# Reordering of the attention pipeline: probability transposes one pair earlier, new order at the batch seam, start-up PSUM banks, and the zero fill of the padded queries

A Trainium2 kernel in raw Bass, reviewed for correctness before it was run.

## The reference

~~~python
import numpy as np
import jax
import jax.numpy as jnp
def _softmax(x, axis=-1):
    return jax.nn.softmax(x, axis=axis)
def _gelu(x):
    return jax.nn.gelu(x, approximate=True)
def _silu(x):
    return jax.nn.silu(x)
def _sigmoid(x):
    return jax.nn.sigmoid(x)
def _layernorm(x, axis=-1, eps=1e-05):
    m = jnp.mean(x, axis=axis, keepdims=True)
    v = jnp.var(x, axis=axis, keepdims=True)
    return (x - m) / jnp.sqrt(v + eps)
def _scatter_add(tgt, idx, src, axis=0):
    return tgt.at[idx].add(src)
def _segment_sum(src, seg, n):
    return jax.ops.segment_sum(src, seg, n)
kernel_name = 'mk_flamingo_gated_d1_seqx_r8_866368'
def setup_inputs(seed: int=0):
    np.random.seed(seed)
    _w = jnp.asarray
    def _rec_inputs():
        import jax
        import jax.numpy as jnp
        _rk = jax.random.key(seed)
        x = -0.0002928 + 1 * jax.random.normal(jax.random.fold_in(_rk, 1), (8, 256, 128), jnp.float32)
        _lenS = 256 - jax.random.randint(jax.random.fold_in(_rk, 7), (8,), 0, max(1, 256 // 4) + 1, jnp.int32)
        _lenS2 = 1601 - jax.random.randint(jax.random.fold_in(_rk, 8), (8,), 0, max(1, 1601 // 4) + 1, jnp.int32)
        _ctx_1024P = jax.random.normal(jax.random.fold_in(_rk, 11), (8, 16, 128), jnp.float32)
        _ctx_1024c = jax.random.dirichlet(jax.random.fold_in(_rk, 511), 0.3 * jnp.ones((16,), jnp.float32), (8, 1601))
        _ctx_1024t = jnp.einsum('bsk,bkd->bsd', _ctx_1024c, _ctx_1024P)
        _ctx_1024t = _ctx_1024t * jax.lax.rsqrt(jnp.mean(jnp.square(_ctx_1024t)) + 1e-12) * 0.953939
        ctx_1024 = -1.39393e-06 + 0.999914 * (_ctx_1024t + 0.3 * jax.random.normal(jax.random.fold_in(_rk, 611), (8, 1601, 128), jnp.float32))
        _validS = jnp.arange(256)[None, :] < _lenS[:, None]
        _validS2 = jnp.arange(1601)[None, :] < _lenS2[:, None]
        _causal = jnp.tril(jnp.ones((256, 256), dtype=bool))
        mask_BxS2_bf0 = jnp.logical_not(jnp.ones((8, 1601), dtype=bool))
        _g = jax.random.normal(jax.random.fold_in(_rk, 9001), (2, 1), jnp.float32)
        _g = jnp.sign(_g) * jnp.maximum(jnp.abs(_g), 1.0) + (_g == 0) * 1.0
        g_xattn = _g[0]
        g_ffn = _g[1]
        return (x, ctx_1024, mask_BxS2_bf0, g_xattn, g_ffn)
    x, ctx_1024, mask_BxS2_bf0, g_xattn, g_ffn = _rec_inputs()
    def _L0_xattn_setup():
        import jax, jax.numpy as jnp
        import numpy as np
        B, S, D = (2, 256, 128)
        H, DK, DV = (16, 64, 64)
        NEG_INF = -1e+30
        key = jax.random.key(seed)
        ks = jax.random.split(key, 12)
        s = 0.02
        return {'queries': jax.random.normal(ks[0], (B, S, D), jnp.float32), 'keys': jax.random.normal(ks[1], (B, S, D), jnp.float32), 'values': jax.random.normal(ks[2], (B, S, D), jnp.float32), 'mask': jnp.zeros((B, S), dtype=bool), 'Wq': jax.random.normal(ks[3], (D, H * DK), jnp.float32) * s, 'bq': jnp.zeros((H * DK,), jnp.float32), 'Wk': jax.random.normal(ks[4], (D, H * DK), jnp.float32) * s, 'bk': jnp.zeros((H * DK,), jnp.float32), 'Wv': jax.random.normal(ks[5], (D, H * DV), jnp.float32) * s, 'bv': jnp.zeros((H * DV,), jnp.float32), 'Wo': jax.random.normal(ks[6], (H * DV, D), jnp.float32) * s, 'bo': jnp.zeros((D,), jnp.float32)}
    _L0_xattn_all = _L0_xattn_setup()
    _L0_xattn_in = {k: v for k, v in _L0_xattn_all.items() if k in ('Wq', 'bq', 'Wk', 'bk', 'Wv', 'bv', 'Wo', 'bo')}
    del _L0_xattn_all
    def _L0_ffn_setup():
        import jax, jax.numpy as jnp
        import numpy as np
        E, D, H = (8, 128, 512)
        B, S = (4, 512)
        TEMPERATURE = 1.0
        key = jax.random.key(seed)
        ks = jax.random.split(key, 7)
        sc = 0.02
        return {'x': jax.random.normal(ks[0], (B, S, D), dtype=jnp.float32), 'W1': jax.random.normal(ks[1], (E, D, H), dtype=jnp.float32) * sc, 'b1': jax.random.normal(ks[2], (E, H), dtype=jnp.float32) * sc, 'W2': jax.random.normal(ks[3], (E, H, D), dtype=jnp.float32) * sc, 'b2': jax.random.normal(ks[4], (E, D), dtype=jnp.float32) * sc, 'Wr': jax.random.normal(ks[5], (D, E), dtype=jnp.float32) * sc, 'br': jax.random.normal(ks[6], (E,), dtype=jnp.float32) * sc}
    _L0_ffn_all = _L0_ffn_setup()
    _L0_ffn_in = {k: v for k, v in _L0_ffn_all.items() if k in ('W1', 'b1', 'W2', 'b2', 'Wr', 'br')}
    del _L0_ffn_all
    return {'x': x, 'ctx_1024': ctx_1024, 'mask_BxS2_bf0': mask_BxS2_bf0, 'g_xattn': g_xattn, 'g_ffn': g_ffn, 'L0_xattn_Wq': _L0_xattn_in['Wq'], 'L0_xattn_bq': _L0_xattn_in['bq'], 'L0_xattn_Wk': _L0_xattn_in['Wk'], 'L0_xattn_bk': _L0_xattn_in['bk'], 'L0_xattn_Wv': _L0_xattn_in['Wv'], 'L0_xattn_bv': _L0_xattn_in['bv'], 'L0_xattn_Wo': _L0_xattn_in['Wo'], 'L0_xattn_bo': _L0_xattn_in['bo'], 'L0_ffn_W1': _L0_ffn_in['W1'], 'L0_ffn_b1': _L0_ffn_in['b1'], 'L0_ffn_W2': _L0_ffn_in['W2'], 'L0_ffn_b2': _L0_ffn_in['b2'], 'L0_ffn_Wr': _L0_ffn_in['Wr'], 'L0_ffn_br': _L0_ffn_in['br']}
def reference(x, ctx_1024, mask_BxS2_bf0, g_xattn, g_ffn, L0_xattn_Wq, L0_xattn_bq, L0_xattn_Wk, L0_xattn_bk, L0_xattn_Wv, L0_xattn_bv, L0_xattn_Wo, L0_xattn_bo, L0_ffn_W1, L0_ffn_b1, L0_ffn_W2, L0_ffn_b2, L0_ffn_Wr, L0_ffn_br):
    import jax
    import jax.numpy as jnp
    def _L0_xattn_ref(queries, keys, values, mask, Wq, bq, Wk, bk, Wv, bv, Wo, bo):
        import jax, jax.numpy as jnp
        import numpy as np
        B, S, D = (2, 256, 128)
        H, DK, DV = (16, 64, 64)
        NEG_INF = -1e+30
        b, sq, _ = queries.shape
        sk = keys.shape[1]
        q = (queries @ Wq + bq).reshape(b, sq, H, DK).transpose(0, 2, 1, 3)
        k = (keys @ Wk + bk).reshape(b, sk, H, DK).transpose(0, 2, 1, 3)
        v = (values @ Wv + bv).reshape(b, sk, H, DV).transpose(0, 2, 1, 3)
        scores = jnp.einsum('bhqd,bhkd->bhqk', q, k) / jnp.sqrt(jnp.float32(DK))
        scores = jnp.where(mask[:, None, None, :], NEG_INF, scores)
        causal = jnp.triu(jnp.ones((sq, sk), dtype=bool), k=1)
        scores = jnp.where(causal[None, None], NEG_INF, scores)
        attn = jax.nn.softmax(scores, axis=-1)
        out = jnp.einsum('bhqk,bhkd->bhqd', attn, v)
        out = out.transpose(0, 2, 1, 3).reshape(b, sq, H * DV)
        return out @ Wo + bo
    def _L0_ffn_ref(x, W1, b1, W2, b2, Wr, br):
        import jax, jax.numpy as jnp
        import numpy as np
        E, D, H = (8, 128, 512)
        B, S = (4, 512)
        TEMPERATURE = 1.0
        routing_logits = (x @ Wr + br) / TEMPERATURE
        routing_probs = jax.nn.softmax(routing_logits, axis=-1)
        indices = jnp.argmax(routing_probs, axis=-1)
        out = jnp.zeros_like(x)
        num_experts = W1.shape[0]
        for i in range(num_experts):
            mask = (indices == i).astype(x.dtype)[..., None]
            xi = x * mask
            h = jax.nn.relu(xi @ W1[i] + b1[i])
            out = out + (h @ W2[i] + b2[i])
        return out
    x = x + jnp.tanh(g_xattn[0]) * _L0_xattn_ref(_layernorm(x, axis=-1), ctx_1024, ctx_1024, mask_BxS2_bf0, L0_xattn_Wq, L0_xattn_bq, L0_xattn_Wk, L0_xattn_bk, L0_xattn_Wv, L0_xattn_bv, L0_xattn_Wo, L0_xattn_bo)
    x = x + jnp.tanh(g_ffn[0]) * _L0_ffn_ref(_layernorm(x, axis=-1), L0_ffn_W1, L0_ffn_b1, L0_ffn_W2, L0_ffn_b2, L0_ffn_Wr, L0_ffn_br)
    return x
_drawn_inputs = setup_inputs
def setup_inputs(seed=0):
    import zlib
    import numpy as np
    out = dict(_drawn_inputs(seed))
    spreads = {'L0_xattn_bq': (0.0, 0.8),
     'L0_xattn_bk': (0.0, 0.8),
     'L0_xattn_bv': (0.0, 0.1),
     'L0_xattn_bo': (0.0, 0.1)}
    factors = {'L0_xattn_Wq': 8.0, 'L0_xattn_Wk': 8.0, 'L0_ffn_b1': 3.915, 'L0_ffn_br': 2.689}
    for name, (base, spread) in spreads.items():
        noise = np.random.default_rng([zlib.crc32(name.encode()), seed]).standard_normal(out[name].shape)
        drawn = base * np.exp(spread * noise) if base else spread * noise
        out[name] = jnp.asarray(drawn.astype(out[name].dtype))
    for name, factor in factors.items():
        out[name] = (out[name] * factor).astype(out[name].dtype)
    return out
~~~

## The kernel before

This version passed the check below.

Parts that the change does not touch are left out, as marked.

~~~python
import concourse.bass as bass
from concourse import mybir
from contextlib import ExitStack
fp32 = mybir.dt.float32
bf16 = mybir.dt.bfloat16
i32 = mybir.dt.int32
u32 = mybir.dt.uint32
u8 = mybir.dt.uint8
ALU = mybir.AluOpType
ACT = mybir.ActivationFunctionType
AX = mybir.AxisListType
P = 128
B, S, D = 8, 256, 128
SK = 1601
H, DK = 16, 64
E, F = 8, 512
QT = S // P
NT = B * QT
PAIRS = H // 2
FC = F // P
W3 = 3 * P
AHEAD = 3
SLOTS = 8
TSLOTS = 4
SCALE = DK ** -0.5
MASKED = -1e30 / SCALE
FLOOR = 5e29
EPS = 1e-5
RS_MAGIC = float(0x5F3759DF)
TAIL = SK - (SK // P) * P
FULL = SK // P
CAP = B * S + 3 * P
PADS = QT + 1
PADROW = E * CAP
ROW = 2 * D + 1
MT = (B * S + E * (P - 1)) // P
RING = 8
NTILES = (MT + RING - 1) // RING * RING
NOBODY = 1 << 20
# ... lines 40 to 54 left out
def wait(engine, sem, value):
    if not isinstance(value, int) or value > 0:
        engine.wait_ge(sem, value)
def flamingo_layer(nc, x, ctx_in, mask, g_attn, g_ffn, wq, bq, wk, bk, wv, bv, wo, bo, w1, b1, w2, b2, wr, br, out):
    ctx = ExitStack()
    with ctx:
        def sb(name, shape, dt=fp32):
            return ctx.enter_context(nc.sbuf_tensor(name, shape, dt))
        def pb(name):
            return ctx.enter_context(nc.psum_tensor(name, [P, 512], fp32))
        def sem(name):
            return ctx.enter_context(nc.semaphore(name))
        sorted_rows = nc.dram_tensor("sorted_rows", (PADROW + P, ROW), fp32, kind="Internal").ap()
# ... lines 68 to 72 left out
        xT, cT = in_T[:, 0:S], in_T[:, S:2 * S]
        q_pad = sb("q_pad", [P, H, S])
        k_T = sb("k_T", [P, PAIRS, S])
        v_nat = sb("v_nat", [P, QT, H * DK])
        o_T = sb("o_T", [P, PAIRS, S])
        masked = sb("masked", [P, 2, W3])
        prob = sb("prob", [P, SLOTS, W3])
        prob_T = sb("prob_T", [P, TSLOTS, W3])
        neg_max = sb("neg_max", [P, SLOTS, QT])
        row_sum = sb("row_sum", [P, SLOTS, QT])
        row_fix = sb("row_fix", [P, SLOTS, QT])
        row_inv = sb("row_inv", [P, SLOTS, QT])
        causal = sb("causal", [P, W3])
        mask_now = sb("mask_now", [P, W3])
# ... lines 87 to 91 left out
        mean_y = sb("mean_y", [B, D])
        wq_s = sb("wq_s", [P, H * DK])
        wk_s = sb("wk_s", [P, H * DK])
        wv_s = sb("wv_s", [P, H * DK])
        wo_s = sb("wo_s", [P, PAIRS, D])
        B1_AT, W2_AT = F, F + FC
        SEL_AT = W2_AT + FC * D
        PACK = SEL_AT + P
# ... lines 100 to 103 left out
        NB = 3 * PAIRS + E * FC
# ... lines 105 to 121 left out
        CTXR = 4
# ... lines 123 to 167 left out
        pad_at = sb("pad_at", [1, E], i32)
        b2_s = sb("b2_s", [E, D])
        empty = sb("empty", [E, D])
        rest = sb("rest", [E, D])
        room = ctx_ring[:, :, :, :].rearrange("p r j d -> p (r j d)")
        tile_in = room[:, 0:RING * ROW].rearrange("p (r n) -> p r n", r=RING)
        tile_out = room[:, RING * ROW:RING * (ROW + D)].rearrange("p (r n) -> p r n", r=RING)
        tile_T = sb("tile_T", [P, 2, P])
        w1_now = sb("w1_now", [P, 2, W2_AT])
        W2R = 4
        w2_now = q_pad[:, :, :].rearrange("p h s -> p (h s)")[:, 0:W2R * (PACK - W2_AT)].rearrange(
            "p (r n) -> p r n", r=W2R)
        hidden = sb("hidden", [P, 2, F])
        ps_s = [pb("ps_s0"), pb("ps_s1")]
        ps_t = [pb("ps_t0"), pb("ps_t1")]
        ps_o = pb("ps_o")
        ps_qk = pb("ps_qk")
        ps_v = pb("ps_v")
        ps_w = pb("ps_w")
        ps_lg = ps_w[:, 0:QT * E].rearrange("p (t e) -> p t e", e=E)
        ps_rk = ps_w[:, 0:QT * E].rearrange("p (t e) -> p t e", e=E)
        ps_ct = ps_w[:, QT * E:QT * E + E]
        ps_mean = ps_w[:, 0:B]
        ps_u = ps_w[:, 0:PAIRS * B]
        ps_y = ps_w[0:B, S:S + D]
        qk_banks, v_banks = [ps_qk, ps_t[0]], [ps_v, ps_t[1]]
        ps_x = ps_s
        ps_h = ps_t
        ps_out = [ps_o, ps_w]
        ps_c = ps_v[0:E, 0:D]
        ps_rest = ps_qk[0:E, 0:D]
        ld_x = [sem(f"ld_x{b}") for b in range(2)]
        ld_c = [sem(f"ld_c{b}") for b in range(2)]
        ld_wq, ld_wk, ld_wv, ld_wo = sem("ld_wq"), sem("ld_wk"), sem("ld_wv"), sem("ld_wo")
        ld_bias, ld_small, ld_mask, ld_ffn = sem("ld_bias"), sem("ld_small"), sem("ld_mask"), sem("ld_ffn")
        packs_zero, sel_ready = sem("packs_zero"), sem("sel_ready")
        ld_ring = [sem(f"ld_ring{r}") for r in range(CTXR)]
        ident_ready, const_ready = sem("ident_ready"), sem("const_ready")
        zero_ready, tails_zero = sem("zero_ready"), sem("tails_zero")
        pool_chain, dve_chain = sem("pool_chain"), sem("dve_chain")
        biasT_done, biasT_ready = sem("biasT_done"), sem("biasT_ready")
        tg_ready, tgbo_ready = sem("tg_ready"), sem("tgbo_ready")
        xnorm_ready, ctxnow_ready = sem("xnorm_ready"), sem("ctxnow_ready")
        inT_done, inT_ready = sem("inT_done"), sem("inT_ready")
        qk_done, v_done = sem("qk_done"), sem("v_done")
        qk_kept, qodd_kept, v_kept = sem("qk_kept"), sem("qodd_kept"), sem("v_kept")
        scores_done, max_ready, exp_done = sem("scores_done"), sem("max_ready"), sem("exp_done")
        inv_ready, prob_ready = sem("inv_ready"), sem("prob_ready")
        probT_done, probT_kept = sem("probT_done"), sem("probT_kept")
        pv_done, oT_kept = sem("pv_done"), sem("oT_kept")
        wo_done, x2_ready = sem("wo_done"), sem("x2_ready")
        residual_ready = sem("residual_ready")
# ... lines 220 to 223 left out
        csum_ready, mean_done, mean_kept = sem("csum_ready"), sem("mean_done"), sem("mean_kept")
        u_done, u_kept, y_done, y_kept = sem("u_done"), sem("u_kept"), sem("y_done"), sem("y_kept")
        b1_ready, col_ready = sem("b1_ready"), sem("col_ready")
        empty_done, empty_kept, rest_done, rest_ready = (sem("empty_done"), sem("empty_kept"), sem("rest_done"),
# ... lines 228 to 272 left out
            sp.dma_start(sorted_rows[PADROW:PADROW + P, :], pad_rows[:, 0, :]).then_inc(padded, 16)
            sp.wait_ge(pad_ready, 1)
            for e in range(E):
                at = sp.value_load(pad_at[0:1, e:e + 1], min_val=0, max_val=PADROW - PADS * P)
                sp.dma_start(sorted_rows[bass.ds(at, PADS * P), :].rearrange("(t p) n -> p t n", p=P),
                             pad_rows[:, :, :]).then_inc(padded, 16)
            sp.wait_ge(table_ready, 1)
            for k in range(RING):
                at = sp.value_load(tile_row[0:1, k:k + 1], min_val=0, max_val=PADROW)
                if k == 0:
                    sp.wait_ge(scattered, 16 * NT)
                sp.dma_start(tile_in[:, k], sorted_rows[bass.ds(at, P), :]).then_inc(tile_loaded[k], 16)
            with sp.Fori(1, NTILES // RING) as i:
                for r in range(RING):
                    at = sp.value_load(tile_row[0:1, bass.ds(i * RING + r, 1)], min_val=0, max_val=PADROW)
                    sp.wait_ge(out_stored[r], i * 16)
                    sp.dma_start(tile_in[:, r], sorted_rows[bass.ds(at, P), :]).then_inc(tile_loaded[r], 16)
        @block.gpsimd
        def _(pool):
            g = nc.gpsimd
            n = Count(pool, pool_chain)
            n.up(g.memset(ident[:, :], 0.0))
            n.wait()
            g.affine_select(out=ident[:, :], in_=ident[:, :], compare_op=ALU.not_equal, fill=1.0, base=0,
                            pattern=[[-1, P]], channel_multiplier=1).then_inc(ident_ready, 1)
            n.up(g.memset(causal[:, :], 0.0))
            n.up(g.memset(ones_b[:, :], 1.0))
            n.up(g.memset(ones_f[:, :], 1.0))
            n.up(g.memset(eye[:, :, :], 0.0))
            n.up(g.memset(packs[:, :, SEL_AT:PACK], 0.0))
            n.wait()
            for c0 in (0, 2 * P):
                g.affine_select(out=causal[:, c0:c0 + P], in_=causal[:, c0:c0 + P], compare_op=ALU.is_ge,
                                fill=MASKED, base=0, pattern=[[-1, P]], channel_multiplier=1
                                ).then_inc(const_ready, 1)
            g.affine_select(out=before[:, :], in_=ones_b[:, :], compare_op=ALU.is_gt, fill=0.0, base=0,
                            pattern=[[1, P]], channel_multiplier=-1).then_inc(const_ready, 1)
            g.memset(mean_w[:, :], 1.0 / SK).then_inc(const_ready, 1)
            g.memset(ones_r[:, :], 1.0).then_inc(const_ready, 1)
            g.memset(relu_b1[:, :, :], 0.0).then_inc(const_ready, 1)
            n.up(g.iota(iota_i[:, :], pattern=[[1, 64]], base=0, channel_multiplier=0))
            g.iota(token_ids[:, :], pattern=[[P, NT]], base=0, channel_multiplier=1).then_inc(const_ready, 1)
            n.up(g.memset(pad_rows[:, :, :], 0.0))
            n.wait()
            g.memset(pad_rows[:, :, 2 * D:ROW].bitcast(i32), NOBODY).then_inc(const_ready, 1)
            g.tensor_scalar(e_less[:, :], iota_i[:, 0:E], -1000.0, None, ALU.add).then_inc(const_ready, 1)
            g.tensor_scalar(region[:, :], iota_i[:, 0:E], float(CAP), None, ALU.mult).then_inc(const_ready, 1)
            g.tensor_scalar(next_row[:, :], iota_i[:, 0:E], float(CAP), None, ALU.mult).then_inc(const_ready, 1)
            g.tensor_scalar(tile_f[:, :], iota_i[0:1, 0:NTILES], 1.0, None, ALU.mult).then_inc(const_ready, 1)
            g.tensor_scalar(steps_f[:, :], iota_i[0:1, 0:B * QT], float(P), None, ALU.mult
                            ).then_inc(const_ready, 1)
# ... lines 324 to 357 left out
            def batch(b, first=False, last=False):
                for j in range(PAIRS):
                    if not (last and j >= PAIRS - AHEAD):
                        for h in range(2):
                            normalise(8 * b + j + AHEAD, h, (2 * (j + AHEAD) + h) % SLOTS)
                    if j == 1:
                        if first:
                            pool.wait_ge(tgbo_ready, 1)
                        residual_of(b)
                    if j == 7 and not first:
                        scatter(b - 1)
                    if first and j + 2 < B:
                        sum_context(j + 2)
            for j in range(AHEAD):
# ... lines 372 to 398 left out
        def _(act):
# ... lines 400 to 402 left out
            def context_now(b):
                act.wait_ge(ld_c[0], 16)
                if not isinstance(b, int) or b > 0:
                    act.wait_ge(ld_c[1], 16 * (B - 1))
                wait(act, inT_done, b)
                s.activation(ctx_now[:, :, :], ctx_nat[:, bass.ds(b * QT, QT), :], ACT.Copy
                             ).then_inc(ctxnow_ready, 1)
            def keep_inT(b):
                act.wait_ge(inT_done, b + 1)
                s.activation(in_T[:, :], ps_qk[:, :], ACT.Copy).then_inc(inT_ready, 1)
            def keep_qk(p, j, bank=ps_qk):
                act.wait_ge(qk_done, p + 1)
                s.activation(q_pad[0:DK, 2 * j, :], bank[0:DK, 0:S], ACT.Identity,
                             bias=bias_T[0:DK, j:j + 1]).then_inc(qk_kept, 1)
                act.wait_ge(qodd_kept, p + 1)
                s.activation(k_T[:, j, :], bank[:, S:2 * S], ACT.Identity,
                             bias=bias_T[:, PAIRS + j:PAIRS + j + 1]).then_inc(qk_kept, 1)
            def keep_oT(b, p, j):
                act.wait_ge(pv_done, p + 1)
                wait(act, wo_done, b)
                s.activation(o_T[:, j, :], ps_o[:, 0:S], ACT.Identity,
                             bias=bias_T[:, 2 * PAIRS + j:2 * PAIRS + j + 1]).then_inc(oT_kept, 1)
            def keep_v(p, j, bank=ps_v):
                act.wait_ge(v_done, p + 1)
                s.activation(v_nat[:, :, j * P:(j + 1) * P],
                             bank[:, 0:S].rearrange("p (t n) -> p t n", t=QT), ACT.Copy).then_inc(v_kept, 1)
            def exponential(p, h, slot):
                head = 2 * p + h
                act.wait_ge(max_ready, 2 * head + 2)
                wait(act, probT_done, head + 1 - SLOTS)
                for t, (lo, hi) in enumerate(((0, P), (P, W3))):
                    s.activation(prob[:, slot, lo:hi], masked[:, slot % 2, lo:hi], ACT.Exp,
# ... lines 435 to 438 left out
                s.activation(x2_T[:, :], ps_w[:, S:2 * S], ACT.Copy).then_inc(x2T_kept, 1)
            def batch(b, first=False, last=False):
                for j in range(PAIRS):
                    if j == 0 and not last:
                        context_now(b + 1)
                    if j == 4 and not first:
                        keep_x2T(b - 1)
                    if not (last and j >= PAIRS - AHEAD):
                        for h in range(2):
                            exponential(8 * b + j + AHEAD, h, (2 * (j + AHEAD) + h) % SLOTS)
                    if not last:
                        if j > 0:
                            keep_qk(8 * (b + 1) + j - 1, j - 1)
                            keep_v(8 * (b + 1) + j - 1, j - 1)
                    if first and j == 7:
                        act.wait_ge(u_done, 1)
                        s.activation(u_T[:, :, :], ps_u.rearrange("p (n b) -> p n b", b=B), ACT.Copy
                                     ).then_inc(u_kept, 1)
                    keep_oT(b, 8 * b + j, j)
                    if j == 0 and not last:
                        keep_inT(b + 1)
                    if first and j == 6:
                        act.wait_ge(mean_done, B)
                        s.activation(ctx_mean[:, :], ps_mean, ACT.Copy).then_inc(mean_kept, 1)
                if not last:
                    keep_qk(8 * (b + 1) + 7, 7)
                    keep_v(8 * (b + 1) + 7, 7)
            context_now(0)
            act.wait_ge(biasT_done, 1)
            s.activation(bias_T[:, :], ps_w[:, 0:NB], ACT.Copy).then_inc(biasT_ready, 1)
            keep_inT(0)
            act.wait_ge(biasT_ready, 1)
            act.wait_ge(zero_ready, 2)
            for j in range(PAIRS):
                keep_qk(j, j, qk_banks[j % 2])
                keep_v(j, j, v_banks[j % 2])
                if j == 1:
                    act.wait_ge(ld_small, 16 * 5)
                    s.activation(tg[:, :], gates[:, :], ACT.Tanh).then_inc(tg_ready, 1)
                if 2 <= j < 2 + AHEAD:
                    for h in range(2):
                        exponential(j - 2, h, 2 * (j - 2) + h)
            batch(0, first=True)
            with act.Fori(1, B - 1) as b:
                batch(b)
            batch(B - 1, last=True)
            keep_x2T(B - 1)
            def keep_tileT(tile, r):
                act.wait_ge(tileT_done, tile + 1)
                s.activation(tile_T[:, r % 2, :], ps_x[r % 2][:, 0:P], ACT.Copy).then_inc(tileT_kept, 1)
            def keep_hidden(tile, r):
                act.wait_ge(h_done, tile + 1)
# ... lines 491 to 505 left out
        def _(dve):
# ... lines 507 to 559 left out
            def invert_sums(p, slot):
                wait(dve, prob_ready, 4 * (p + 1) - 2 * SLOTS)
                n.wait()
                v.reciprocal(row_inv[:, slot:slot + 2, :], row_fix[:, slot:slot + 2, :]).then_inc(inv_ready, 1)
            def keep_probT(p, h, slot):
                head = 2 * p + h
                dve.wait_ge(probT_done, head + 1)
                wait(dve, pv_done, p - 1)
                v.tensor_copy(prob_T[:, slot % TSLOTS, :], ps_t[slot % 2][:, 0:W3]).then_inc(probT_kept, 1)
            def keep_qodd(p, j, bank=ps_qk):
                dve.wait_ge(qk_done, p + 1)
                v.tensor_scalar(q_pad[DK:P, 2 * j + 1, :], bank[DK:P, 0:S], bias_T[DK:P, j:j + 1], None, ALU.add
                                ).then_inc(qodd_kept, 1)
            def second_norm(b, step, bank=ps_w):
                a, y, t_ = rs_a[:, 0:QT], rs_y[:, 0:QT], rs_t[:, 0:QT]
# ... lines 575 to 639 left out
                    n.wait()
                    n.up(v.reduce_sum(slot_f[:, :], rank[:, :, :], AX.X))
                elif step == 3:
                    n.wait()
                    v.tensor_copy(slot_i[:, :], slot_f[:, :]).then_inc(slots_ready, 1)
            def between(b, j, at, first):
                if first:
                    return
                here = 6 * j + at
                if 4 <= here < 20:
                    second_norm(b - 1, here - 4)
                if 30 <= here < 36:
                    choose(b - 1, here - 30)
                if 38 <= here < 42:
                    place(b - 1, here - 38)
            def batch(b, first=False, last=False):
                for j in range(PAIRS):
                    p = 8 * b + j
                    ahead = not (last and j >= PAIRS - AHEAD)
                    if j == 0 and not last:
                        normalise_x(b + 1)
                    for h in range(2):
                        if ahead:
                            maximum(p + AHEAD, h, (2 * (j + AHEAD) + h) % SLOTS)
                        between(b, j, 2 * h, first)
                        keep_probT(p, h, (2 * j + h) % SLOTS)
                        between(b, j, 2 * h + 1, first)
                    if not last and j > 0:
                        keep_qodd(8 * (b + 1) + j - 1, j - 1)
                    if ahead:
                        fix_sums(p + AHEAD, 2 * (j + AHEAD) % SLOTS)
                    between(b, j, 4, first)
                    if ahead:
                        invert_sums(p + AHEAD, 2 * (j + AHEAD) % SLOTS)
                    between(b, j, 5, first)
                    if j == PAIRS - AHEAD - 1 and not last:
                        dve.wait_ge(max_ready, 4 * 8 * (b + 1))
                        mask_of(b + 1)
                    if first:
                        if j == 5:
                            n.up(v.tensor_copy(mask_f[:, :], mask_rows[:, :]))
                            n.wait()
                            v.tensor_tensor_scan(blind[:, :], mask_f[:, :], mask_f[:, :], 1.0, ALU.min, ALU.min
                                                 ).then_inc(y_kept, 1)
                        if j == 7:
                            dve.wait_ge(y_done, 1)
                            n.up(v.tensor_copy(mean_y[:, :], ps_y))
                            n.wait()
                            v.tensor_tensor(mean_rows[:, :, :], mean_y[:, None, :].to_broadcast([B, B, D]),
                                            ident[0:B, 0:B, None].to_broadcast([B, B, D]), ALU.mult
                                            ).then_inc(y_kept, 1)
                if not last:
                    keep_qodd(8 * (b + 1) + 7, 7)
            q_v = q_pad[:, :, :].rearrange("p (n two) s -> p n two s", two=2)
            v.memset(q_v[0:DK, :, 1, :], 0.0).then_inc(zero_ready, 1)
            v.memset(q_v[DK:P, :, 0, :], 0.0).then_inc(zero_ready, 1)
            dve.wait_ge(ld_x[0], 16)
            norm_stats(0)
            norm_sums(0)
            norm_scales(0, QT)
            normalise_x(0)
            dve.wait_ge(ld_mask, 16 * 2)
            dve.wait_ge(const_ready, CONSTS)
            mask_of(0)
            dve.wait_ge(biasT_ready, 1)
            dve.wait_ge(zero_ready, 2)
            for j in range(PAIRS):
                keep_qodd(j, j, qk_banks[j % 2])
                if 2 <= j < 2 + AHEAD:
                    for h in range(2):
                        maximum(j - 2, h, 2 * (j - 2) + h)
                if 3 <= j < 3 + AHEAD:
                    fix_sums(j - 3, 2 * (j - 3))
                    invert_sums(j - 3, 2 * (j - 3))
                if j == 1:
                    dve.wait_ge(ld_x[1], 16)
                    norm_stats(1)
                if j > 1:
                    norm_sums(j - 1)
                    norm_stats(j)
            norm_sums(PAIRS - 1)
            norm_scales(QT, NT)
            n.up(v.tensor_scalar(relu_b1[:, :, :], bias_T[:, 3 * PAIRS:NB].rearrange("p (e c) -> p e c", e=E), 0.0, None,
                                 ALU.max))
            v.tensor_copy(packs[:, :, B1_AT:W2_AT], bias_T[:, 3 * PAIRS:NB].rearrange("p (e c) -> p e c", e=E)
                          ).then_inc(b1_ready, 1)
            n.wait()
            v.tensor_tensor(relu_col[:, :, :, :], relu_b1[:, :, :, None].to_broadcast([P, E, FC, E]),
                            eye[:, :, None, :].to_broadcast([P, E, FC, E]), ALU.mult).then_inc(col_ready, 1)
            batch(0, first=True)
            dve.wait_ge(ld_small, 16 * 5)
            dve.wait_ge(const_ready, CONSTS)
            with dve.Fori(1, B - 1) as b:
                n.enter(b - 1, PER_BATCH)
                batch(b)
                n.leave(B - 2)
            batch(B - 1, last=True)
            v.tensor_copy(pad_at[:, :], next_row[0:1, :]).then_inc(pad_ready, 1)
            dve.wait_ge(empty_done, 1)
            n.up(v.tensor_copy(empty[:, :], ps_c))
            n.wait()
            v.tensor_tensor(empty[:, :], empty[:, :], b2_s[:, :], ALU.add).then_inc(empty_kept, 1)
            for step in range(16):
                second_norm(B - 1, step, ps_qk)
            dve.wait_ge(rest_done, 1)
            v.tensor_tensor(rest[:, :], ps_rest, b2_s[:, :], ALU.add).then_inc(rest_ready, 1)
            for step in range(6):
                choose(B - 1, step)
            for step in range(4):
                place(B - 1, step)
            n.up(v.tensor_tensor(count_1[:, :], next_row[0:1, :], region[0:1, :], ALU.subtract))
            n.wait()
            n.up(v.tensor_tensor(full_c[:, :, :], count_1[:, :, None].to_broadcast([1, E, B * QT]),
                                 steps_f[:, None, :].to_broadcast([1, E, B * QT]), ALU.is_gt))
            n.wait()
# ... lines 755 to 816 left out
        def _(pe):
# ... lines 818 to 820 left out
            def input_transposes(b):
                pe.wait_ge(xnorm_ready, 2 * b + 2)
                pe.wait_ge(ctxnow_ready, b + 1)
                wait(pe, qk_kept, 16 * b)
                wait(pe, qodd_kept, 8 * b)
                for t in range(QT):
                    t_.transpose(ps_qk[:, t * P:(t + 1) * P], x_norm[:, t, :], ident[:, :])
                for t in range(QT):
                    last = t_.transpose(ps_qk[:, S + t * P:S + (t + 1) * P], ctx_now[:, t, :], ident[:, :])
                last.then_inc(inT_done, 1)
            def project_qk(b, j, bank=ps_qk, free=None):
                p = 8 * b + j
                if j == 0:
                    pe.wait_ge(inT_ready, b + 1)
                free = p if free is None else free
                wait(pe, qk_kept, 2 * free)
                wait(pe, qodd_kept, free)
                mm(bank[:, 0:S], wq_s[:, j * P:(j + 1) * P], xT)
                mm(bank[:, S:2 * S], wk_s[:, j * P:(j + 1) * P], cT).then_inc(qk_done, 1)
            def project_v(b, j, bank=ps_v, free=None):
                p = 8 * b + j
                wait(pe, v_kept, p if free is None else free)
                for t in range(QT):
                    last = mm(bank[:, t * P:(t + 1) * P], cT[:, t * P:(t + 1) * P], wv_s[:, j * P:(j + 1) * P])
                last.then_inc(v_done, 1)
            def scores(p, j, h):
                head = 2 * p + h
                pe.wait_ge(qk_kept, 2 * p + 2)
                if h == 1:
                    pe.wait_ge(qodd_kept, p + 1)
                wait(pe, max_ready, 2 * (head - 1))
                mm(ps_s[h][:, 0:P], q_pad[:, 2 * j + h, 0:P], k_T[:, j, 0:P])
                mm(ps_s[h][:, P:W3], q_pad[:, 2 * j + h, P:S], k_T[:, j, :]).then_inc(scores_done, 1)
            def transpose_probs(p, h, slot):
                head = 2 * p + h
                pe.wait_ge(prob_ready, 2 * head + 2)
                wait(pe, probT_kept, head - 1)
                for i in range(3):
                    last = t_.transpose(ps_t[slot % 2][:, i * P:(i + 1) * P], prob[:, slot, i * P:(i + 1) * P],
                                        ident[:, :])
                last.then_inc(probT_done, 1)
            def values(p, j):
                pe.wait_ge(probT_kept, 2 * p + 2)
                pe.wait_ge(v_kept, p + 1)
                wait(pe, oT_kept, p)
                for t in range(QT):
                    for h in range(2):
                        slot = (2 * j + h) % TSLOTS
                        last = mm(ps_o[h * DK:(h + 1) * DK, t * P:S],
                                  v_nat[:, t, (2 * j + h) * DK:(2 * j + h + 1) * DK],
                                  prob_T[:, slot, t * S:t * S + S - t * P], start=t == 0, stop=t == QT - 1)
                last.then_inc(pv_done, 1)
            def output_projection(b):
                pe.wait_ge(oT_kept, 8 * b + 8)
                wait(pe, slots_ready, b)
                for t in range(QT):
                    for c in range(PAIRS):
                        mm(ps_w[:, t * P:(t + 1) * P], o_T[:, c, t * P:(t + 1) * P], wo_s[:, c, :],
                           start=c == 0, stop=False)
                    last = mm(ps_w[:, t * P:(t + 1) * P], blind[:, t * P:(t + 1) * P],
                              mean_rows[:, bass.ds(b, 1), :], start=False, stop=True)
                last.then_inc(wo_done, 1)
            def norm_transposes(b):
                pe.wait_ge(rows_ready, 2 * b + 2)
                for t in range(QT):
                    last = t_.transpose(ps_w[:, S + t * P:S + (t + 1) * P], rows[:, t, D:2 * D], ident[:, :])
                last.then_inc(x2T_done, 1)
            def router(b):
                pe.wait_ge(x2T_kept, b + 1)
                for t in range(QT):
                    last = mm(ps_lg[:, t, :], x2_T[:, t * P:(t + 1) * P], wr_s[:, :])
                last.then_inc(logits_done, 1)
            def ranks(b):
                pe.wait_ge(choice_ready, b + 1)
                mm(ps_rk[:, 0, :], before[:, :], choice_b[:, 0, :])
                mm(ps_rk[:, 1, :], before[:, :], choice_b[:, 1, :], stop=False)
                mm(ps_rk[:, 1, :], ones_b[:, :], choice_b[:, 0, :], start=False)
                mm(ps_ct, ones_b[:, :], choice_b[:, 0, :], stop=False)
                mm(ps_ct, ones_b[:, :], choice_b[:, 1, :], start=False).then_inc(rank_done, 1)
            def mean_of(b):
                r = b % CTXR
                pe.wait_ge(csum_ready, b + 1)
                for i in range(3):
# ... lines 904 to 915 left out
            def last_projection(c):
                b = B - 1
                if c == 0:
                    pe.wait_ge(qk_kept, 16 * B)
                    pe.wait_ge(qodd_kept, 8 * B)
                    for t in range(QT):
                        mm(ps_qk[:, t * P:(t + 1) * P], blind[:, t * P:(t + 1) * P], mean_rows[:, b, :], stop=False,
                           loose=True)
                pe.wait_ge(oT_kept, 8 * b + c + 1)
                for t in range(QT):
                    last = mm(ps_qk[:, t * P:(t + 1) * P], o_T[:, c, t * P:(t + 1) * P], wo_s[:, c, :],
                              start=False, stop=c == PAIRS - 1, loose=True)
                if c == PAIRS - 1:
                    last.then_inc(wo_done, 1)
            def empty_product(e):
                if e == 0:
                    pe.wait_ge(b1_ready, 1)
                    pe.wait_ge(col_ready, 1)
                    pe.wait_ge(ld_ffn, 16 * (E + 2))
                    pe.wait_ge(v_kept, 8 * B)
                for c in range(FC):
                    last = mm(ps_c, relu_col[:, e, c, :], w2_s[:, e, c, :], start=e + c == 0,
                              stop=e + c == E + FC - 2)
                if e == E - 1:
                    last.then_inc(empty_done, 1)
            def batch(b, first=False, last=False):
                for j in range(PAIRS):
                    p = 8 * b + j
                    for h in range(2):
                        if not (last and j >= PAIRS - AHEAD):
                            scores(p + AHEAD, (j + AHEAD) % PAIRS, h)
                        if first and j == 0 and h == 0:
                            pe.wait_ge(qk_kept, 16)
                            pe.wait_ge(qodd_kept, 8)
                            pe.wait_ge(v_kept, 8)
                        transpose_probs(p, h, (2 * j + h) % SLOTS)
                    if not last and j > 0:
                        project_qk(b + 1, j - 1)
                        project_v(b + 1, j - 1)
                    if first and j == 0:
                        pe.wait_ge(ld_wo, 16)
                    if first and j < PAIRS - 1:
                        mean_of(j)
                    if first and j == PAIRS - 2:
                        mean_of(PAIRS - 1)
                    if first and j == PAIRS - 1:
                        means_through_wv()
                    if j == 6 and not first:
                        ranks(b - 1)
                    if last:
                        empty_product(j)
                    values(p, j)
                    if last and j > 0:
                        last_projection(j - 1)
                    if j == 0 and not last:
                        input_transposes(b + 1)
                    if j == 3 and not first:
                        norm_transposes(b - 1)
                    if j == 4 and not first:
                        router(b - 1)
                if first:
                    means_through_wo()
                if not last:
                    project_qk(b + 1, 7)
                    project_v(b + 1, 7)
                if first:
                    pe.wait_ge(y_kept, 2)
                if last:
                    last_projection(PAIRS - 1)
                else:
                    output_projection(b)
            pe.wait_ge(ident_ready, 1)
            input_transposes(0)
            pe.wait_ge(ld_bias, 16 * 4)
            t_.transpose(ps_w[:, 0:NB], bias_rows[:, :], ident[0:NB, 0:NB]).then_inc(biasT_done, 1)
            pe.wait_ge(ld_wq, 16)
            pe.wait_ge(ld_wk, 16)
            pe.wait_ge(ld_wv, 16)
            for j in range(PAIRS):
                project_qk(0, j, qk_banks[j % 2], j - 1)
                project_v(0, j, v_banks[j % 2], j - 1)
                if 1 <= j < 1 + AHEAD:
                    for h in range(2):
                        scores(j - 1, j - 1, h)
            pe.wait_ge(const_ready, CONSTS)
            batch(0, first=True)
            pe.wait_ge(ld_small, 16 * 5)
            with pe.Fori(1, B - 1) as b:
                batch(b)
            batch(B - 1, last=True)
            pe.wait_ge(empty_kept, 1)
            norm_transposes(B - 1)
            mm(ps_rest, others_p[0:E, :], empty[:, :]).then_inc(rest_done, 1)
            router(B - 1)
            ranks(B - 1)
            def tile_transpose(tile, r, turn):
                pe.wait_ge(tile_loaded[r], 16 * turn + 16)
                wait(pe, tileT_kept, tile - 1)
                t_.transpose(ps_x[r % 2][:, 0:P], tile_in[:, r, D:2 * D], ident[:, :]).then_inc(tileT_done, 1)
            def first_product(tile, r):
                pe.wait_ge(tileT_kept, tile + 1)
                pe.wait_ge(w1_ready, tile + 1)
                wait(pe, h_kept, FC * (tile - 1))
                for c in range(FC):
                    last = mm(ps_h[r % 2][:, c * P:(c + 1) * P], w1_now[:, r % 2, c * P:(c + 1) * P],
                              tile_T[:, r % 2, :])
                last.then_inc(h_done, 1)
            def second_product(tile, r):
                wait(pe, out_ready, tile - 1)
                pe.wait_ge(w2_ready, tile + 1)
                mm(ps_out[r % 2][:, 0:D], w2_now[0:E, r % W2R, SEL_AT - W2_AT:PACK - W2_AT], rest[:, :], stop=False)
# ... lines 1027 to 1054 left out
CONSTS = 16
PER_BATCH = 37
_INS = ['x', 'ctx_1024', 'mask_BxS2_bf0', 'g_xattn', 'g_ffn', 'L0_xattn_Wq', 'L0_xattn_bq', 'L0_xattn_Wk', 'L0_xattn_bk',
        'L0_xattn_Wv', 'L0_xattn_bv', 'L0_xattn_Wo', 'L0_xattn_bo', 'L0_ffn_W1', 'L0_ffn_b1', 'L0_ffn_W2', 'L0_ffn_b2',
        'L0_ffn_Wr', 'L0_ffn_br']
def kernel(**inputs):
# ... lines 1061 to 1065 left out
    for name in _INS:
        a = np.ascontiguousarray(inputs[name])
        arrays[f"in_{name}"] = a
        args.append(nc.dram_tensor(f"in_{name}", a.shape, mybir.dt.from_np(a.dtype), kind="ExternalInput").ap())
    result = nc.dram_tensor("out_0", (B, S, D), fp32, kind="ExternalOutput").ap()
# ... lines 1071 to 1074 left out
~~~

## The change

The change takes waiting time out of the attention loop. The probability transpose and its copy to SBUF run one head pair ahead of the value product, with pair 0 handled before the first batch. At the batch seam the last V projection and the output projection go before the last QK projection, so that the tensor engine has work while the last `o_T` block is copied out. The start-up projections swap banks so that the transpose banks come free one projection earlier, and half of the zero fill of `q_pad` moves from the vector engine to GpSimd.

~~~diff
--- before.py
+++ after.py
@@ -189,9 +189,9 @@
         ps_ct = ps_w[:, QT * E:QT * E + E]
         ps_mean = ps_w[:, 0:B]
         ps_u = ps_w[:, 0:PAIRS * B]
         ps_y = ps_w[0:B, S:S + D]
-        qk_banks, v_banks = [ps_qk, ps_t[0]], [ps_v, ps_t[1]]
+        qk_banks, v_banks = [ps_t[0], ps_qk], [ps_t[1], ps_v]
         ps_x = ps_s
         ps_h = ps_t
         ps_out = [ps_o, ps_w]
         ps_c = ps_v[0:E, 0:D]
@@ -294,8 +294,10 @@
             n.up(g.memset(ident[:, :], 0.0))
             n.wait()
             g.affine_select(out=ident[:, :], in_=ident[:, :], compare_op=ALU.not_equal, fill=1.0, base=0,
                             pattern=[[-1, P]], channel_multiplier=1).then_inc(ident_ready, 1)
+            q_v = q_pad[:, :, :].rearrange("p (n two) s -> p n two s", two=2)
+            g.memset(q_v[DK:P, :, 0, :], 0.0).then_inc(zero_ready, 1)
             n.up(g.memset(causal[:, :], 0.0))
             n.up(g.memset(ones_b[:, :], 1.0))
             n.up(g.memset(ones_f[:, :], 1.0))
             n.up(g.memset(eye[:, :, :], 0.0))
@@ -460,10 +462,10 @@
                     if first and j == 6:
                         act.wait_ge(mean_done, B)
                         s.activation(ctx_mean[:, :], ps_mean, ACT.Copy).then_inc(mean_kept, 1)
                 if not last:
+                    keep_v(8 * (b + 1) + 7, 7)
                     keep_qk(8 * (b + 1) + 7, 7)
-                    keep_v(8 * (b + 1) + 7, 7)
             context_now(0)
             act.wait_ge(biasT_done, 1)
             s.activation(bias_T[:, :], ps_w[:, 0:NB], ACT.Copy).then_inc(biasT_ready, 1)
             keep_inT(0)
@@ -661,9 +663,10 @@
                     for h in range(2):
                         if ahead:
                             maximum(p + AHEAD, h, (2 * (j + AHEAD) + h) % SLOTS)
                         between(b, j, 2 * h, first)
-                        keep_probT(p, h, (2 * j + h) % SLOTS)
+                        if not (last and j == PAIRS - 1):
+                            keep_probT(p + 1, h, (2 * j + 2 + h) % SLOTS)
                         between(b, j, 2 * h + 1, first)
                     if not last and j > 0:
                         keep_qodd(8 * (b + 1) + j - 1, j - 1)
                     if ahead:
@@ -691,9 +694,8 @@
                 if not last:
                     keep_qodd(8 * (b + 1) + 7, 7)
             q_v = q_pad[:, :, :].rearrange("p (n two) s -> p n two s", two=2)
             v.memset(q_v[0:DK, :, 1, :], 0.0).then_inc(zero_ready, 1)
-            v.memset(q_v[DK:P, :, 0, :], 0.0).then_inc(zero_ready, 1)
             dve.wait_ge(ld_x[0], 16)
             norm_stats(0)
             norm_sums(0)
             norm_scales(0, QT)
@@ -725,8 +727,10 @@
                           ).then_inc(b1_ready, 1)
             n.wait()
             v.tensor_tensor(relu_col[:, :, :, :], relu_b1[:, :, :, None].to_broadcast([P, E, FC, E]),
                             eye[:, :, None, :].to_broadcast([P, E, FC, E]), ALU.mult).then_inc(col_ready, 1)
+            for h in range(2):
+                keep_probT(0, h, h)
             batch(0, first=True)
             dve.wait_ge(ld_small, 16 * 5)
             dve.wait_ge(const_ready, CONSTS)
             with dve.Fori(1, B - 1) as b:
@@ -870,12 +874,13 @@
                                   v_nat[:, t, (2 * j + h) * DK:(2 * j + h + 1) * DK],
                                   prob_T[:, slot, t * S:t * S + S - t * P], start=t == 0, stop=t == QT - 1)
                 last.then_inc(pv_done, 1)
             def output_projection(b):
-                pe.wait_ge(oT_kept, 8 * b + 8)
                 wait(pe, slots_ready, b)
                 for t in range(QT):
                     for c in range(PAIRS):
+                        if t == 0 and c >= PAIRS - 2:
+                            pe.wait_ge(oT_kept, 8 * b + c + 1)
                         mm(ps_w[:, t * P:(t + 1) * P], o_T[:, c, t * P:(t + 1) * P], wo_s[:, c, :],
                            start=c == 0, stop=False)
                     last = mm(ps_w[:, t * P:(t + 1) * P], blind[:, t * P:(t + 1) * P],
                               mean_rows[:, bass.ds(b, 1), :], start=False, stop=True)
@@ -943,13 +948,10 @@
                     p = 8 * b + j
                     for h in range(2):
                         if not (last and j >= PAIRS - AHEAD):
                             scores(p + AHEAD, (j + AHEAD) % PAIRS, h)
-                        if first and j == 0 and h == 0:
-                            pe.wait_ge(qk_kept, 16)
-                            pe.wait_ge(qodd_kept, 8)
-                            pe.wait_ge(v_kept, 8)
-                        transpose_probs(p, h, (2 * j + h) % SLOTS)
+                        if not (last and j == PAIRS - 1):
+                            transpose_probs(p + 1, h, (2 * j + 2 + h) % SLOTS)
                     if not last and j > 0:
                         project_qk(b + 1, j - 1)
                         project_v(b + 1, j - 1)
                     if first and j == 0:
@@ -974,17 +976,16 @@
                     if j == 4 and not first:
                         router(b - 1)
                 if first:
                     means_through_wo()
-                if not last:
-                    project_qk(b + 1, 7)
-                    project_v(b + 1, 7)
-                if first:
-                    pe.wait_ge(y_kept, 2)
                 if last:
                     last_projection(PAIRS - 1)
                 else:
+                    project_v(b + 1, 7)
+                    if first:
+                        pe.wait_ge(y_kept, 2)
                     output_projection(b)
+                    project_qk(b + 1, 7)
             pe.wait_ge(ident_ready, 1)
             input_transposes(0)
             pe.wait_ge(ld_bias, 16 * 4)
             t_.transpose(ps_w[:, 0:NB], bias_rows[:, :], ident[0:NB, 0:NB]).then_inc(biasT_done, 1)
@@ -997,8 +998,13 @@
                 if 1 <= j < 1 + AHEAD:
                     for h in range(2):
                         scores(j - 1, j - 1, h)
             pe.wait_ge(const_ready, CONSTS)
+            pe.wait_ge(qk_kept, 2 * (PAIRS - 1))
+            pe.wait_ge(qodd_kept, PAIRS - 1)
+            pe.wait_ge(v_kept, PAIRS - 1)
+            for h in range(2):
+                transpose_probs(0, h, h)
             batch(0, first=True)
             pe.wait_ge(ld_small, 16 * 5)
             with pe.Fori(1, B - 1) as b:
                 batch(b)
~~~

## The check

The check is the build for the chip, then a run in the instruction-level simulator with its race detector on. The run must end, and the outputs must be finite and agree with the reference within bounds. The ways it can end:

A. it passes
B. a data race: two accesses to the same memory (SBUF, PSUM or DRAM) that nothing orders, a PSUM bank conflict among them
C. a semaphore race: a wait that different increments can meet, or an increment or clear that is not ordered with a wait and can change what the wait sees
D. deadlock or hang: instructions wait on each other for ever, whether the build finds the cycle, the simulator stops, or the run times out
E. NaN or inf turns up in an output or on the way
F. wrong values: finite, but they differ from the reference by more than the check allows
G. a read of memory that was never written or still holds another tile's data, or an access out of bounds
H. the build refuses the kernel: no space, an operand or instruction that the hardware rules do not allow, or a check of the builder such as low-precision accumulation
I. the chip stops the program with an error

## The review, before the run

**Transposes one pair ahead (least trusted place).** In step `j`, PE runs `transpose_probs(p + 1, h, (2 * j + 2 + h) % SLOTS)` and DVE runs `keep_probT(p + 1, ...)`.
- Coverage: pair 0 is in both prologues. The batches cover pairs 1 to 63, and the guard `last and j == PAIRS - 1` drops pair 64 on both engines.
- Slots: at `j = 7` the slot is `(16 + h) % 8 = h`, which `values(8(b+1), 0)` reads. Modulo `TSLOTS` the slots also match for every other `j`.
- Bank `ps_t[h]`: `wait(pe, probT_kept, head - 1)` means that head-2, its previous user, has been copied out.
- `prob_T`: four slots hold two pairs. With argument p+1, DVE waits for `pv_done` ≥ p, so pair p-1, the previous owner, has been consumed.
- `prob` reuse still waits on `probT_done` ≥ head+1-8.

**Deadlock, step j.**
- `transpose_probs(p+1)` needs `prob_ready` from Pool step j-2, which needs `inv_ready` from DVE step j-2. It also needs `probT_kept` ≥ 2p+1+h, from DVE step j-1.
- `values(p)` needs `probT_kept` ≥ 2p+2, also from DVE step j-1.
- DVE's `keep_probT(p+1)` needs `values(p-1)`, from PE step j-1.
- `place` starts at `here = 38`, which is j=6 between the two `keep_probT` calls. `ranks(b-1)` on PE needs only DVE step 5 results by then, so even a wait on `rank_done` there closes no cycle.
- `residual_of(b)` at Pool j=1 precedes the normalise of pair 8b+5, now needed at PE j=4. `second_norm(b-1)` ends at `here = 19` (j=3), before that need.

**First batch.** DVE waits for `y_done` at j=7, after `keep_probT(8)`, `keep_qodd(14)` and `invert_sums`. PE reaches `means_through_wo` without any later DVE work. It then issues `project_v(1,7)`, waits for `y_kept` ≥ 2 and runs the output projection.

**Batch seam.**
- PE order is `project_v`, `output_projection`, `project_qk`. ACT order is `keep_oT(b,7)`, `keep_v`, `keep_qk`. These agree.
- DVE's final `keep_qodd` waits only for `qk_done`.
- In `output_projection`, blocks 0 to 6 of `o_T` are covered because `values(8b+7)` already waited for `oT_kept` ≥ 8b+7. Block 7 has its own wait of 8b+8 before its first use at t=0, and t=1 follows in order.
- `ps_w` is still guarded by `slots_ready` ≥ b, or by `y_kept` for b=0.
- `v_nat` block 7 is rewritten after `v_done` of a projection issued after `values(8b+7)`.
- `in_T` is rewritten only after `input_transposes(b+1)`, which follows both last projections on PE.

**Start-up banks.**
- Even j now uses `ps_t`, odd j uses `ps_qk`/`ps_v`. The last `ps_t` user is j=6.
- `qk_kept` ≥ 14, `qodd_kept` ≥ 7 and `v_kept` ≥ 7 mean exactly that projections 0 to 6 have been copied out.
- j=7 sits in `ps_qk`/`ps_v`. `input_transposes(1)` (16 and 8) and `project_v(1,0)` (8) protect it.
- `project_qk(0,1)` reuses `ps_qk` after `keep_inT(0)`, because j=0 waited for `inT_ready`.
- The Trainium skill's PSUM page makes bank and 32-partition quadrant the unit of conflict. The ACT and DVE reads of one QK bank stay in partition halves until `qodd_kept`, as before.

**Zero fill.**
- `zero_ready` now gets one increment from Pool and one from DVE. Both shown waits ask for 2, the shown total, so neither increment can stand in for the other.
- The halves are partition-disjoint. PE sees both through ACT's wait followed by `qk_kept`.
- The target is SBUF, so GpSimd may write it.

**Other counts.** No `n.up` is added or removed in the DVE loop, so `PER_BATCH = 37` holds. The new Pool memset is outside the `pool_chain` count.

**Last batch and tail.** `empty_product` waits for `v_kept` ≥ 64 and `last_projection` for 128 and 64. `ps_h` reuses `ps_t` after `values(63)`, which needed `probT_kept` ≥ 128.

**Numerics and shapes.** Operands, dtypes and accumulation order are unchanged.

The remaining doubt is the code left out, such as another wait on `zero_ready` or an unseen Pool wait.

A 0.90, B 0.03, C 0.015, D 0.03, E 0.003, F 0.01, G 0.005, H 0.005, I 0.002.

Forecast: A

## The result

The version failed with a data race.

~~~text
RaceCondition: Serialization hazard (Pool instruction with Q7 core 4 writing SBUF partitions 64-79 then Pool instruction with Q7 core 0 writing SBUF partitions 64-79): the earlier instruction is Pool instruction #7 and engine Pool is only synchronized with Pool instructions through #5 when the current instruction issues; two Q7 cores both reading, or both writing, the same 16 SBUF partitions at the same time can corrupt data and hang the Pool engine (seen on trn2 hardware). Make the Pool engine wait for the earlier instruction's completion before it issues the current one.
Earlier instruction:
I-516 :  PL TensorScalarAffineSelect out=[dt.float32@ident_set:[[128, 128], [1, 128]]] in=[R[Pool_val_1065353216_517], dt.float32@ident_set:[[128, 128], [1, 128]]] base=0 pattern=[[-1, 128]] channel_multiplier=1 compare_op=AluOpType.not_equal fill_value=nan  update:S[ident_ready]++1
Current instruction:
I-519 :  PL Memset out=[dt.float32@q_pad_set+262144:[[4096, 64], [512, 8], [1, 256]]] mode=Const constant=0  update:S[zero_ready]++1
~~~

## The repair

A later version passed the same check. Against the failing version:

~~~diff
--- before.py
+++ after.py
@@ -197,19 +197,19 @@
         ps_c = ps_v[0:E, 0:D]
         ps_rest = ps_qk[0:E, 0:D]
         ld_x = [sem(f"ld_x{b}") for b in range(2)]
         ld_c = [sem(f"ld_c{b}") for b in range(2)]
         ld_wq, ld_wk, ld_wv, ld_wo = sem("ld_wq"), sem("ld_wk"), sem("ld_wv"), sem("ld_wo")
         ld_bias, ld_small, ld_mask, ld_ffn = sem("ld_bias"), sem("ld_small"), sem("ld_mask"), sem("ld_ffn")
         packs_zero, sel_ready = sem("packs_zero"), sem("sel_ready")
         ld_ring = [sem(f"ld_ring{r}") for r in range(CTXR)]
         ident_ready, const_ready = sem("ident_ready"), sem("const_ready")
-        zero_ready, tails_zero = sem("zero_ready"), sem("tails_zero")
+        even_zero, odd_zero, tails_zero = sem("even_zero"), sem("odd_zero"), sem("tails_zero")
         pool_chain, dve_chain = sem("pool_chain"), sem("dve_chain")
         biasT_done, biasT_ready = sem("biasT_done"), sem("biasT_ready")
         tg_ready, tgbo_ready = sem("tg_ready"), sem("tgbo_ready")
         xnorm_ready, ctxnow_ready = sem("xnorm_ready"), sem("ctxnow_ready")
         inT_done, inT_ready = sem("inT_done"), sem("inT_ready")
         qk_done, v_done = sem("qk_done"), sem("v_done")
         qk_kept, qodd_kept, v_kept = sem("qk_kept"), sem("qodd_kept"), sem("v_kept")
         scores_done, max_ready, exp_done = sem("scores_done"), sem("max_ready"), sem("exp_done")
         inv_ready, prob_ready = sem("inv_ready"), sem("prob_ready")
@@ -290,19 +290,21 @@
         @block.gpsimd
         def _(pool):
             g = nc.gpsimd
             n = Count(pool, pool_chain)
             n.up(g.memset(ident[:, :], 0.0))
             n.wait()
             g.affine_select(out=ident[:, :], in_=ident[:, :], compare_op=ALU.not_equal, fill=1.0, base=0,
                             pattern=[[-1, P]], channel_multiplier=1).then_inc(ident_ready, 1)
             q_v = q_pad[:, :, :].rearrange("p (n two) s -> p n two s", two=2)
-            g.memset(q_v[DK:P, :, 0, :], 0.0).then_inc(zero_ready, 1)
+            pool.wait_ge(ident_ready, 1)
+            g.memset(q_v[DK:P, :, 0, :], 0.0).then_inc(even_zero, 1)
+            pool.wait_ge(even_zero, 1)
             n.up(g.memset(causal[:, :], 0.0))
             n.up(g.memset(ones_b[:, :], 1.0))
             n.up(g.memset(ones_f[:, :], 1.0))
             n.up(g.memset(eye[:, :, :], 0.0))
             n.up(g.memset(packs[:, :, SEL_AT:PACK], 0.0))
             n.wait()
             for c0 in (0, 2 * P):
                 g.affine_select(out=causal[:, c0:c0 + P], in_=causal[:, c0:c0 + P], compare_op=ALU.is_ge,
                                 fill=MASKED, base=0, pattern=[[-1, P]], channel_multiplier=1
@@ -464,19 +466,20 @@
                         s.activation(ctx_mean[:, :], ps_mean, ACT.Copy).then_inc(mean_kept, 1)
                 if not last:
                     keep_v(8 * (b + 1) + 7, 7)
                     keep_qk(8 * (b + 1) + 7, 7)
             context_now(0)
             act.wait_ge(biasT_done, 1)
             s.activation(bias_T[:, :], ps_w[:, 0:NB], ACT.Copy).then_inc(biasT_ready, 1)
             keep_inT(0)
             act.wait_ge(biasT_ready, 1)
-            act.wait_ge(zero_ready, 2)
+            act.wait_ge(even_zero, 1)
+            act.wait_ge(odd_zero, 1)
             for j in range(PAIRS):
                 keep_qk(j, j, qk_banks[j % 2])
                 keep_v(j, j, v_banks[j % 2])
                 if j == 1:
                     act.wait_ge(ld_small, 16 * 5)
                     s.activation(tg[:, :], gates[:, :], ACT.Tanh).then_inc(tg_ready, 1)
                 if 2 <= j < 2 + AHEAD:
                     for h in range(2):
                         exponential(j - 2, h, 2 * (j - 2) + h)
@@ -688,29 +691,28 @@
                             dve.wait_ge(y_done, 1)
                             n.up(v.tensor_copy(mean_y[:, :], ps_y))
                             n.wait()
                             v.tensor_tensor(mean_rows[:, :, :], mean_y[:, None, :].to_broadcast([B, B, D]),
                                             ident[0:B, 0:B, None].to_broadcast([B, B, D]), ALU.mult
                                             ).then_inc(y_kept, 1)
                 if not last:
                     keep_qodd(8 * (b + 1) + 7, 7)
             q_v = q_pad[:, :, :].rearrange("p (n two) s -> p n two s", two=2)
-            v.memset(q_v[0:DK, :, 1, :], 0.0).then_inc(zero_ready, 1)
+            v.memset(q_v[0:DK, :, 1, :], 0.0).then_inc(odd_zero, 1)
             dve.wait_ge(ld_x[0], 16)
             norm_stats(0)
             norm_sums(0)
             norm_scales(0, QT)
             normalise_x(0)
             dve.wait_ge(ld_mask, 16 * 2)
             dve.wait_ge(const_ready, CONSTS)
             mask_of(0)
             dve.wait_ge(biasT_ready, 1)
-            dve.wait_ge(zero_ready, 2)
             for j in range(PAIRS):
                 keep_qodd(j, j, qk_banks[j % 2])
                 if 2 <= j < 2 + AHEAD:
                     for h in range(2):
                         maximum(j - 2, h, 2 * (j - 2) + h)
                 if 3 <= j < 3 + AHEAD:
                     fix_sums(j - 3, 2 * (j - 3))
                     invert_sums(j - 3, 2 * (j - 3))
                 if j == 1:
~~~

## Which parts matter

Each of these was run through the same check:

- only the part of the repair at lines 707 to 707 (from `dve.wait_ge(zero_ready, 2)`) of the failing version: failed with a data race, as before

## Why

**The fault.** Three consecutive GpSimd instructions in the changed start-up are concerned, and the message names the first two:

- `g.affine_select(out=ident[:, :], ...)`, with `.then_inc(ident_ready, 1)`
- `g.memset(q_v[DK:P, :, 0, :], 0.0).then_inc(zero_ready, 1)`, which is new
- `n.up(g.memset(causal[:, :], 0.0))`

No wait stands between any two of them. The last `n.wait()` comes before the `affine_select`. That instruction raises `ident_ready`, and GpSimd does not wait for it there.

**The partitions.** The message prints the `affine_select` output as `[[128, 128], [1, 128]]`, which is all 128 partitions. It prints the memset output at `q_pad_set+262144` with `[[4096, 64], [512, 8], [1, 256]]`. One partition row of `q_pad` is 16 × 256 = 4096 elements, and 262144 / 4096 = 64. The memset therefore starts at partition 64 and covers 64 partitions.

**The cores.** The message gives partitions 64-79 to Q7 core 4 in the earlier instruction and to core 0 in the memset. The share of a core is thus counted from the operand's first partition; this is inferred from the message. Core 0 finishes its part of `ident` on partitions 0-15 and can go on to the memset on 64-79. Core 4 may still be writing `ident` on 64-79 at that time.

The tensors `ident` and `q_pad` do not overlap, and the hazard does not need them to. The checker objects to two cores writing the same 16 partitions when nothing orders the two instructions.

The version before had unwaited neighbours too, for example the memsets of `causal` and `ones_b`. All the GpSimd instructions of that shown block start at partition 0, so a given 16 partitions stay with one core.

**What removes it.** `pool.wait_ge(ident_ready, 1)` makes GpSimd wait for the completion of the `affine_select` before it issues the memset. This closes exactly the pair that the message names.

`pool.wait_ge(even_zero, 1)` closes the mirror case. Without it, core 4 could start `causal` on partitions 64-79 while core 0 still fills `q_pad` there. The run stopped at the first pair, so the second is shown by reasoning only; a version with the first wait alone was not run.

Both waits order the instructions by completion. They cure the fault and do not merely silence the check.

**The semaphore split.** `zero_ready` had one increment from GpSimd and one from the vector engine. A GpSimd wait for 1 could have been met by the vector engine's increment. A wait for 2 would have tied GpSimd to the vector engine's memset; this was not run. The separate `even_zero` lets GpSimd wait for its own memset alone. The two waits on ScalarE replace the old wait for 2 and keep its meaning.

**What has nothing to do with it.** Dropping `dve.wait_ge(zero_ready, 2)` alone still failed with a data race, as before. The repair can drop it because `keep_qodd` writes `q_pad[DK:P, 2 * j + 1, :]`. Those are odd heads on the upper partitions, which neither zero fill touches.

The earlier transposes, the new seam order, the swapped start-up banks and the split wait in `output_projection` stay as they were in the version that passed.

## On a chip

Yes, by the tool message: two Q7 cores writing the same 16 partitions at the same time "can corrupt data and hang the Pool engine (seen on trn2 hardware)". The Trainium skill's "GPSIMD Engine Reference" supports the missing order, since consecutive Pool instructions are no barrier between the cores, but its measured harm is a stale read. The harm from two writers rests on the message alone.

## The review in hindsight

The fault was missed in the paragraph on the zero fill: "The halves are partition-disjoint." The step compared the new GpSimd memset with the vector engine's memset of the same tensor and with the later readers of `q_pad`. That sentence is true, but nothing in the paragraph compares the memset with the GpSimd instructions next to it, which touch other tensors.

A second line is right about the counts and went no further: "The new Pool memset is outside the `pool_chain` count." No `n.wait()` on GpSimd stands between the memset and the instruction before it or the one after it. The instruction before it signals only `ident_ready`, on which GpSimd does not wait.

The code showed the unusual part before any run. `q_v[DK:P, ...]` starts at partition 64, while the other GpSimd operands of that shown block start at partition 0 and the two neighbours cover all 128 partitions. The Trainium skill's "GPSIMD Engine Reference" says that one core can start the next instruction while others still write the last one. That was reason enough to look at the neighbours. The page gives each core fixed partitions, however; the shift of core 0 to partitions 64-79 appears only in the message.

The pipeline, seam and bank arguments are consistent with the later pass.

## What to carry to other kernels

When work moves to GpSimd, compare each new instruction with every GpSimd instruction before and after it that no completion wait separates from it, even if the tensors differ. If both write, or both read, through operands that start at different partitions and overlap in partitions, put a completion wait or an explicit drain between them. Give such a wait a semaphore that no other engine raises, because a wait for less than the shared total can be met by another engine.
